# Earlier schedule for the second batch's token preparation and for the Winograd operand sums of batch 0, with fewer scratch buffers

A Trainium2 kernel in Tile, reviewed for correctness before it was run.

## The reference

~~~python
import numpy as np
import jax
import jax.numpy as jnp
def _softmax(x, axis=-1):
    return jax.nn.softmax(x, axis=axis)
def _gelu(x):
    return jax.nn.gelu(x, approximate=True)
def _silu(x):
    return jax.nn.silu(x)
def _sigmoid(x):
    return jax.nn.sigmoid(x)
def _layernorm(x, axis=-1, eps=1e-05):
    m = jnp.mean(x, axis=axis, keepdims=True)
    v = jnp.var(x, axis=axis, keepdims=True)
    return (x - m) / jnp.sqrt(v + eps)
def _scatter_add(tgt, idx, src, axis=0):
    return tgt.at[idx].add(src)
def _segment_sum(src, seg, n):
    return jax.ops.segment_sum(src, seg, n)
kernel_name = 'mk_cond_seq_d1_seqx_r2_8b4419'
def setup_inputs(seed: int=0):
    np.random.seed(seed)
    _w = jnp.asarray
    def _rec_inputs():
        import jax
        import jax.numpy as jnp
        _rk = jax.random.key(seed)
        x = -0.0003929 + 0.9999 * jax.random.normal(jax.random.fold_in(_rk, 1), (4, 1024, 512), jnp.float32)
        _lenS = 1024 - jax.random.randint(jax.random.fold_in(_rk, 7), (4,), 0, max(1, 1024 // 4) + 1, jnp.int32)
        _lenS2 = 1024 - jax.random.randint(jax.random.fold_in(_rk, 8), (4,), 0, max(1, 1024 // 4) + 1, jnp.int32)
        cond_256 = -0.0209273 + 1.04763 * jax.random.normal(jax.random.fold_in(_rk, 11), (4, 128), jnp.float32)
        return (x, cond_256)
    x, cond_256 = _rec_inputs()
    def _L0_cond_setup():
        import jax, jax.numpy as jnp
        import numpy as np
        EPS = 1e-06
        def act_quant(x):
            scale = 127.0 / jnp.clip(jnp.max(jnp.abs(x), axis=-1, keepdims=True), 1e-05, None)
            return jnp.clip(jnp.round(x * scale), -128.0, 127.0) / scale
        def weight_quant(w):
            scale = 1.0 / jnp.clip(jnp.mean(jnp.abs(w)), 1e-05, None)
            return jnp.clip(jnp.round(w * scale), -1.0, 1.0) / scale
        key = jax.random.key(seed)
        k0, k1, k2, k3, k4 = jax.random.split(key, 5)
        B, S, D, FF, C = (4, 2048, 512, 2048, 128)
        return {'x': jax.random.normal(k0, (B, S, D), jnp.float32), 'cond': jax.random.normal(k1, (B, C), jnp.float32), 'norm_w': jax.random.normal(k2, (D, C), jnp.float32) * 0.02, 'up_w': jax.random.normal(k3, (2 * FF, D), jnp.float32) * 0.02, 'down_w': jax.random.normal(k4, (D, FF), jnp.float32) * 0.02}
    _L0_cond_all = _L0_cond_setup()
    _L0_cond_in = {k: v for k, v in _L0_cond_all.items() if k in ('norm_w', 'up_w', 'down_w')}
    del _L0_cond_all
    return {'x': x, 'cond_256': cond_256, 'L0_cond_norm_w': _L0_cond_in['norm_w'], 'L0_cond_up_w': _L0_cond_in['up_w'], 'L0_cond_down_w': _L0_cond_in['down_w']}
def reference(x, cond_256, L0_cond_norm_w, L0_cond_up_w, L0_cond_down_w):
    import jax
    import jax.numpy as jnp
    def _L0_cond_ref(x, cond, norm_w, up_w, down_w):
        import jax, jax.numpy as jnp
        import numpy as np
        EPS = 1e-06
        def act_quant(x):
            scale = 127.0 / jnp.clip(jnp.max(jnp.abs(x), axis=-1, keepdims=True), 1e-05, None)
            return jnp.clip(jnp.round(x * scale), -128.0, 127.0) / scale
        def weight_quant(w):
            scale = 1.0 / jnp.clip(jnp.mean(jnp.abs(w)), 1e-05, None)
            return jnp.clip(jnp.round(w * scale), -1.0, 1.0) / scale
        scale = cond @ norm_w.T + 1.0
        ms = jnp.mean(x * x, axis=-1, keepdims=True)
        h = x * (scale[:, None, :] * jax.lax.rsqrt(ms + EPS))
        u = h @ up_w.T
        val, gate = jnp.split(u, 2, axis=-1)
        h = val * jax.nn.gelu(gate, approximate=False)
        hq = h + jax.lax.stop_gradient(act_quant(h) - h)
        wq = down_w + jax.lax.stop_gradient(weight_quant(down_w) - down_w)
        y = hq @ wq.T
        return y + x
    x = _L0_cond_ref(x, cond_256, L0_cond_norm_w, L0_cond_up_w, L0_cond_down_w)
    return x
_drawn_inputs = setup_inputs
def setup_inputs(seed=0):
    import zlib
    import numpy as np
    out = dict(_drawn_inputs(seed))
    spreads = {}
    factors = {}
    for name, (base, spread) in spreads.items():
        noise = np.random.default_rng([zlib.crc32(name.encode()), seed]).standard_normal(out[name].shape)
        drawn = base * np.exp(spread * noise) if base else spread * noise
        out[name] = jnp.asarray(drawn.astype(out[name].dtype))
    for name, factor in factors.items():
        out[name] = (out[name] * factor).astype(out[name].dtype)
    return out
~~~

## The kernel before

This version passed the check below.

Parts that the change does not touch are left out, as marked.

~~~python
from contextlib import ExitStack
from itertools import islice, zip_longest
import concourse.bass as bass
import concourse.tile as tile
from concourse import bass_isa, mybir
from concourse.masks import make_identity
from concourse._compat import with_exitstack
F32 = mybir.dt.float32
F16 = mybir.dt.float16
BF16 = mybir.dt.bfloat16
F8 = mybir.dt.float8e4
I32 = mybir.dt.int32
AF = mybir.ActivationFunctionType
ALU = mybir.AluOpType
AX = mybir.AxisListType
PSUM = bass.MemoryType.PSUM
P = 128
EXPONENT = 0x7F800000
MAGIC = 1.5 * 2.0**23
EPS = 1e-6
W_UP = 2.0**12
X_UP = 2.0**8
C_ALL = 7
PLACE = {4: 0, 5: 1, 6: 2, 2: 3, 3: 4, 0: 5, 1: 6}
Y_FROM, Y_TO = 3, 5
W_AT = {
# ... lines 27 to 39 left out
):
    nc = tc.nc
    PE, ACT, DVE, POOL, SP = nc.tensor, nc.scalar, nc.vector, nc.gpsimd, nc.sync
    B, S, D = x.shape
    C = cond.shape[1]
    FF = down_w.shape[1]
    TOK = 512
    HALF = D // 2
    NA = TOK // P
    NK = D // P
    NJ = FF // P
# ... lines 51 to 53 left out
    cpool = ctx.enter_context(tc.tile_pool(name="const", bufs=1))
    sm = ctx.enter_context(tc.tile_pool(name="small", bufs=2))
    wpool = ctx.enter_context(tc.tile_pool(name="work", bufs=2))
    psum = ctx.enter_context(tc.tile_pool(name="psum", bufs=2, space=PSUM))
    ident = cpool.tile([P, P], F32, name="ident")
    neghalf = cpool.tile([P, 4], F32, name="neghalf")
    DVE.memset(neghalf, -0.5)
    emask = cpool.tile([P, 2], I32, name="emask")
    DVE.memset(emask, EXPONENT)
    undo_up = cpool.tile([P, 2], F32, name="undo_up")
    DVE.memset(undo_up, 1.0 / W_UP)
    unmagic = cpool.tile([P, 1], F32, name="unmagic")
    DVE.memset(unmagic, -MAGIC)
    one = cpool.tile([P, 1], F32, name="one")
    DVE.memset(one, 1.0)
    ones = one.to_broadcast([P, P])
    R = cpool.tile([P, 2, NA * 2048], F32, name="R")
    M_AT = NA * C_ALL * HALF
    NSLOT = NJ + 2
    H = cpool.tile([P, NSLOT, 2, TOK], F32, name="H")
    wd = cpool.tile([P, 2, 4, NJ // 2, P], BF16, name="wd")
    wd8 = wd.bitcast(F8).rearrange("p c k j (o y) -> p c k j o y", y=2)
    SXY = cpool.tile([P, 2, 7, 2, HALF], F16, name="SXY")
# ... lines 77 to 79 left out
    for n in (1, 2, 4, 8, 16):
        DVE.tensor_scalar(col[:, n : 2 * n], col[:, :n], float(n), None, ALU.add)
    DVE.transpose(row, col)
    DVE.memset(ident, 0.0)
# ... lines 84 to 98 left out
    XP = R[:, 0, 0:4096].bitcast(F16)
    XP = XP.rearrange("p (l k t) -> p l k t", l=2, k=NK)
# ... lines 101 to 104 left out
    FAST = NJ - 2
# ... lines 106 to 118 left out
    def bank(tag, bufs, shape=None, name=None):
        return psum.tile(shape or [P, TOK], F32, name=name or tag, tag=tag, bufs=bufs)
    def po_bank(name, shape=None):
        return bank("po", 3, shape, name)
    scT = cpool.tile([P, NK, B], F32, name="scT")
    dx = cpool.tile([P, B], F32, name="dx")
    ux = cpool.tile([P, B], F32, name="ux")
# ... lines 126 to 142 left out
    def cond_scale_rest():
# ... lines 144 to 148 left out
        DVE.tensor_tensor(v, w, s, ALU.mult)
        DVE.tensor_reduce(scT[:, :, 1:].rearrange("p k b -> p b k"), v, AX.X, ALU.add)
    def cond_largest(b0, b1):
        v = scT[:, :, b0:b1]
        DVE.tensor_scalar(v, v, 1.0, None, ALU.add)
        mx = sm.tile([P, B], F32, name=f"mx_{b0}", tag="mx")[:, : b1 - b0]
        DVE.tensor_reduce(
# ... lines 156 to 162 left out
    def cond_range_steps(pm, b0, b1):
        n = b1 - b0
        dg = sm.tile([B, B], F32, name=f"dg_{b0}", tag="dg")[:n, :n]
        yield dg
        d4 = sm.tile([B, 1], F32, name=f"d4_{b0}", tag="d4")[:n]
# ... lines 168 to 189 left out
    def cond_rows():
        pr = po_bank("pr", [NK * B, P])
        PE.transpose(pr, scT.rearrange("p k b -> p (k b)"), ident)
        rows = sm.tile([NK * B, P], F32, name="rows", bufs=1)
        DVE.tensor_copy(rows, pr)
        SP.dma_start(out=rows_dram, in_=rows)
    def cond_load_scale(b):
        sc = wpool.tile([P, D], F32, name=f"sc_{b}", tag="sc", bufs=1)
        SP.dma_start(
            out=sc.rearrange("p (k q) -> p k q", k=NK),
            in_=rows_dram.rearrange("(k b) q -> b k q", b=B)[b].partition_broadcast(P),
        )
        return sc
    def cond_bring(b, sc):
        DVE.tensor_scalar(sc, sc, ux[:, b : b + 1], None, ALU.mult)
    sw = cpool.tile([P, NJ, 2], F32, name="sw")
    sg0 = sm.tile([P, NJ, 2], F32, name="sg_0", tag="sg")
    up_v = up_w.rearrange("(t j p) d -> j p t d", t=2, p=P)
    W_SLOT = {1: 12, 2: 13, 0: 14}
    W_EARLY = {3: 11, 4: 6, 5: 7, 6: 9, 7: 10, 8: 11}
    ROW_SLOT = {2: 16, 3: 8, 4: 15, 5: 16}
# ... lines 211 to 221 left out
    def w_largest(j, t0=0, t1=2):
        t = slice(t0, t1)
        am = sm.tile([P, 2], F32, name=f"wam_{j}_{t0}", tag="wam")[:, t]
        DVE.tensor_reduce(am, wn(j)[:, t], AX.X, ALU.max, apply_absolute_value=True)
        return am
    def w_factor_steps(j, am, t0=0, t1=2):
# ... lines 228 to 234 left out
        if j not in iv:
            iv[j] = sm.tile([P, 2], F32, name=f"iv_{j}", tag="iv", bufs=3)
# ... lines 237 to 250 left out
    ROWS = 2
    LATE = 6
    def w_scale(j, ts=(1, 0), eng=None):
        eng = eng or (ACT if j >= ROWS else POOL)
        for t in ts:
            w, r = wn(j)[:, t], iv[j][:, t : t + 1]
# ... lines 257 to 260 left out
    def w_turn(j, banks=None, ts=(1, 0)):
        if j not in pw:
            pw[j] = banks or [po_bank(f"pw_{j}_{t}") for t in (1, 0)]
        for t in ts:
# ... lines 265 to 272 left out
    def w_rows(j):
        v = H[:, ROW_SLOT.get(j, 15 + j % 2)].bitcast(F16).rearrange("p t d -> p (t d)")
        n = v.rearrange("p (n w f) -> p n w f", n=4, w=2)
        f = wn(j).rearrange("p t (n f) -> p (t n) f", n=2)
        c = slice(int(j >= FAST), 4)
        ACT.copy(n[:, c, 0], f[:, c])
        DVE.tensor_tensor(n[:, c, 1], f[:, c], n[:, c, 0], ALU.subtract)
        SP.dma_start_transpose(
            s_tile(j)[:, 3 + c.start : 7].rearrange("p n w (k f) -> p (n w k) f", k=2),
# ... lines 282 to 291 left out
    def w_low(j, ts=(1, 0)):
        gate, a21, a22 = a_parts(j)
        g, v = (p.rearrange("p (n f) -> p n f", n=2) for p in pw[j])
        if 1 in ts:
            DVE.tensor_tensor(gate[:, :, 1], g, gate[:, :, 0], ALU.subtract)
        if 0 in ts:
            DVE.tensor_tensor(a21[:, 1], v[:, 0], a21[:, 0], ALU.subtract)
            DVE.tensor_tensor(a22[:, 1], v[:, 1], a22[:, 0], ALU.subtract)
    def s_sums(j, eng=POOL):
        v = wn(j).rearrange("p t (n f) -> p t n f", n=2)
        a11, a12, a21, a22 = v[:, 1, 0], v[:, 1, 1], v[:, 0, 0], v[:, 0, 1]
        eng.tensor_tensor(sf[:, 0], a21, a22, ALU.add)
        eng.tensor_tensor(sf[:, 2], a11, a21, ALU.subtract)
        eng.tensor_tensor(sf[:, 1], sf[:, 0], a11, ALU.subtract)
        eng.tensor_tensor(sf[:, 3], a12, sf[:, 1], ALU.subtract)
    s_rows = {}
    def s_parts(j):
        if j >= FAST:
            if j not in s_rows:
                s_rows[j] = [
                    wpool.tile([P, 2, 2, HALF], F16, name=f"s_rows_{j}_{n}", tag="xr") for n in range(2)
# ... lines 313 to 320 left out
    def s_low(j, eng):
        for s, f in s_parts(j):
            eng.tensor_tensor(s[:, :, 1], f, s[:, :, 0], ALU.subtract)
    def s_spill(j):
        def out(c0, c1, v):
# ... lines 326 to 330 left out
        if j < ROWS:
            out(0, C_ALL, s)
            return
        if j >= FAST:
            for n in range(2):
                v = s_rows[j][n].rearrange("p c w f -> p (c w f)")
# ... lines 337 to 345 left out
        out(3, 4, A21[:, j % 3 : j % 3 + 1])
    def s_load(g, c0, c1, turn=False):
        s, d = s_tile(g)[:, c0:c1], s_dram[g % NJ, :, c0 * 2 * HALF : c1 * 2 * HALF]
        if turn:
            SP.dma_start_transpose(s.rearrange("p c w (k f) -> p (c w k) f", k=2), d)
        else:
# ... lines 352 to 360 left out
    wmean = cpool.tile([P, 1], F32, name="wmean")
    wsc = cpool.tile([P, 1], F32, name="wsc")
    wsum = cpool.tile([P, 2 * NK], F32, name="wsum")
    HF = FF // 2
    ND = 2 * NK
# ... lines 366 to 372 left out
    def d_sum(n):
        jk = wpool.tile([P, HF], BF16, name=f"djk_{n}", tag="gm", bufs=1)
        ACT.activation(jk, d_part(n), AF.Abs, accum_out=wsum[:, n : n + 1])
    def d_total():
        part = sm.tile([P, 1], F32, name="wpart", bufs=1)
        DVE.tensor_reduce(part, wsum, AX.X, ALU.add)
        return part
    def d_mean(part):
# ... lines 381 to 386 left out
    def d_fetch(n):
        v = wpool.tile([P, HF], F32, name=f"dn_{n}", tag=("xn", "xt", "nx")[n % 3], bufs=1)
# ... lines 389 to 393 left out
    def d_sign(n):
        y = n % 2
        if y == 0:
            tn[n // 2] = wpool.tile([P, HF], BF16, name=f"tn_{n}", tag="xr")
# ... lines 398 to 404 left out
    D_SUMS = [("T1", "B12", "B11"), ("T2", "B22", "T1"), ("T3", "B22", "B12"), ("T4", "B21", "T2")]
    def d_sums(ns):
        for n, c in [(n, c) for n in ns for c in range(2)]:
            o, m, l = (w_block(name) for name in D_SUMS[n])
            DVE.tensor_tensor(o[:, c], m[:, c], l[:, c], ALU.subtract, saturate=False)
    def rsqrt(ssq, rs, eng=POOL):
        eng.tensor_scalar(ssq, ssq, 1.0 / D, EPS, ALU.mult, ALU.add)
        POOL.tensor_tensor(rs, ssq, neghalf[:, : rs.shape[-1]], ALU.pow)
    class Tokens:
        def __init__(self, b, a, at=None, nx_at=None):
            self.b, self.a = b, a
            if at is None:
                if b == 1 and a % 2:
                    v = wpool.tile([P, 2 * TOK], F32, name=f"xa_{b}_{a}", tag="am", bufs=1)
                    self.xn = v.rearrange("p (h d) -> p h d", h=2)
                else:
                    self.xn = wpool.tile([P, 2, D], F32, name=f"xn_{b}_{a}", tag="xn", bufs=1)
                self.xt = wpool.tile([P, 4, HALF], F32, name=f"xt_{b}_{a}", tag="xt", bufs=1)
# ... lines 423 to 429 left out
        def norm(self):
            b, a = self.b, self.a
            jk = self.xt.rearrange("p (h n) d -> p h (n d)", h=2)
            ssq = sm.tile([P, 2], F32, name=f"ssq_{b}_{a}", tag="ssq")
            self.rs = sm.tile([P, 2], F32, name=f"rs_{b}_{a}", tag="rs")
# ... lines 435 to 438 left out
            rsqrt(ssq, self.rs)
        def scale(self, sc):
            xn, xt = self.xn, self.xt
            for h in range(2):
                r = self.rs[:, h : h + 1]
                if self.b == 1:
                    DVE.scalar_tensor_tensor(xn[:, h], xn[:, h], r, sc, ALU.mult, ALU.mult)
                else:
                    ACT.activation(xn[:, h], xn[:, h], AF.Copy, scale=r)
                    POOL.tensor_tensor(xn[:, h], xn[:, h], sc, ALU.mult)
            if self.b > 1:
                self.sums()
        def sums(self):
            xn, xt = self.xn, self.xt
            b11, b21 = xn[:, 0, :HALF], xn[:, 0, HALF:]
            b12, b22 = xn[:, 1, :HALF], xn[:, 1, HALF:]
            POOL.tensor_tensor(xt[:, 3], b22, b12, ALU.subtract)
            POOL.tensor_tensor(xt[:, 1], b12, b11, ALU.subtract)
            POOL.tensor_tensor(xt[:, 2], xt[:, 3], b11, ALU.add)
            POOL.tensor_tensor(xt[:, 0], b21, xt[:, 2], ALU.subtract)
        def parts(self):
            nx = self.nx
# ... lines 461 to 465 left out
        def high(self):
            if self.nx_at is None:
                self.nx = wpool.tile(
# ... lines 469 to 477 left out
        def low(self, eng):
            for n, f in self.parts():
                eng.tensor_tensor(n[:, :, 1], f, n[:, :, 0], ALU.subtract)
        def turn(self):
            SP.dma_start_transpose(
                t_view(self.b)[:, self.a].rearrange("p c l k t -> p (c l k) t"),
                self.nx.rearrange("p c l d -> p (c l d)"),
            )
    TERMS = [(w, 1 - w, k) for w in (1, 0) for k in range(2)] + [(0, 0, k) for k in range(2)]
    FIRST = {0: (0, 0), 1: (2, 0), 2: (2, 1)}
    def operand(b, c, l, k):
        if b:
            return t_view(b)[:, :, c, l, k, :]
        if c in FIRST:
            k0, h = FIRST[c]
            v = XP[:, l, k0 + k, h * TOK : (h + 1) * TOK]
        else:
            v = T0[:, c - 3, l, k]
        return v.rearrange("p (a t) -> p a t", t=P)
    def product(c, g, ps, start, stop):
        s = s_tile(g)[:, PLACE[c]]
        s = s.rearrange("p w (k f) -> p w k f", k=2)
        o = ps.rearrange("p (a t) -> p a t", t=P)
        for n, (w, l, k) in enumerate(TERMS):
            PE.matmul(
                o, s[:, w, k, :], operand(g // NJ, c, l, k),
                start=start and n == 0, stop=stop and n == len(TERMS) - 1,
                skip_group_check=True,
            )
    def plain(j, t, h, ps):
        gate, a21, a22 = a_parts(j)
        a = [gate[:, 0], gate[:, 1]] if t else [a21, a22]
        a = [v.rearrange("p w (k f) -> p w k f", k=2) for v in a]
        terms = [(w, 1 - w, k) for k in range(NK) for w in (1, 0)]
        high = [(0, 0, k) for k in range(NK)]
        terms = high + terms if j < 2 else terms + high
        for n, (w, l, k) in enumerate(terms):
            PE.matmul(
                ps, a[k // 2][:, w, k % 2, :], XP[:, l, k, h * TOK : (h + 1) * TOK],
                start=n == 0, stop=n == len(terms) - 1,
            )
    TMP = [R[:, 1, n : n + 2 * TOK].rearrange("p (k t) -> p k t", k=2) for n in (7168, 5376, 3584)]
    TMP.append(H[:, 15])
    def t0_whole(m, k0, h, eng=DVE):
        v = XP[:, :, k0 : k0 + 2, h * TOK : (h + 1) * TOK]
        eng.tensor_tensor(TMP[m], v[:, 0], v[:, 1], ALU.add)
    def t0_sum(o, m, l, op, eng=DVE):
        eng.tensor_tensor(TMP[o], TMP[m], TMP[l], op)
    def t0_high(o, c):
        ACT.copy(T0[:, c, 0], TMP[o])
    def t0_low(o, c, eng=DVE):
        eng.tensor_tensor(T0[:, c, 1], TMP[o], T0[:, c, 0], ALU.subtract)
    sg = {0: sg0}
    def gains(b):
        sg[b] = sm.tile([P, NJ, 2], F32, name=f"sg_{b}", tag="sg")
        DVE.tensor_scalar(sg[b], sw, dx[:, b : b + 1], None, ALU.mult)
    def gain(g, t):
        return sg[g // NJ][:, g % NJ, t : t + 1]
    def h_half(g, h):
        return h_slots(g)[:, 0, h]
    def nothing():
        pass
    WHOLE = 6
    def plain_half(j, h, between=nothing):
        whole = j == WHOLE
        tag = ("po", 3) if whole else ("A", 2) if h or j == 1 else ("B", 1)
        pg = bank(*tag, name=f"pg_{j}_{h}")
        plain(j, 1, h, pg)
        t1 = wpool.tile([P, TOK], F32, name=f"g_{j}_{h}", tag="t1")
        ACT.activation(t1, pg, AF.Gelu, scale=gain(j, 1))
        between()
        pv = bank(*(("po", 3) if whole and not h else ("E", 2)), name=f"pv_{j}_{h}")
        plain(j, 0, h, pv)
        DVE.scalar_tensor_tensor(h_half(j, h), pv, gain(j, 0), t1, ALU.mult, ALU.mult)
    def plain_first(between):
        ps = {1: bank("B", 1, name="pg_0_0"), 0: bank("A", 2, name="pv_0_0")}
        gate, a21, a22 = a_parts(0)
# ... lines 555 to 558 left out
        for n, (t, w, l, k) in enumerate(order):
# ... lines 560 to 563 left out
            PE.matmul(
                ps[t], a[:, w, k % 2, :], XP[:, l, k, :TOK],
                start=w + l + k == 0, stop=l == 1 and k == NK - 1,
            )
        t1 = wpool.tile([P, TOK], F32, name="g_0_0", tag="t1")
# ... lines 569 to 573 left out
    ):
        up = g < B * NJ
        prev = live.pop(g - 1, None)
        def first_value():
            product(5, g, cur["A"], False, True)
            cur["t2"] = wpool.tile([P, TOK], F32, name=f"t2_{g}", tag="t2")
            ACT.copy(cur["t2"], cur["A"])
        if up:
# ... lines 582 to 589 left out
            cur["v"] = wpool.tile([P, TOK], F32, name=f"v_{g}", tag="v")
            ACT.copy(cur["v"], cur["E"])
            if not prev:
                first_value()
            product(1, g, pb, False, True)
            cur["t1"] = wpool.tile([P, TOK], F32, name=f"t1_{g}", tag="t1")
# ... lines 596 to 601 left out
        x()
        if up and prev:
            first_value()
        mid[0]()
        y()
        if prev:
            product(2, g - 1, prev["E"], False, True)
            DVE.tensor_tensor(prev["t2"], prev["E"], prev["t2"], ALU.add)
        mid[1]()
        if prev:
            ACT.activation(prev["t2"], prev["t2"], AF.Gelu, scale=gain(g - 1, 1))
        if up:
            product(6, g, cur["A"], False, True)
            DVE.tensor_tensor(cur["v"], cur["A"], cur["v"], ALU.add)
        mid[2]()
        if prev:
# ... lines 618 to 622 left out
    def pair_max(b, i, h):
# ... lines 624 to 628 left out
        def largest():
            gm.append(wpool.tile([P, TOK], F32, name=f"gm_{b}_{i}_{h}", tag="gm", bufs=1))
            DVE.tensor_reduce(gm[0], v, AX.X, ALU.max, apply_absolute_value=True)
        return [largest, lambda: DVE.tensor_tensor(m, m, gm[0], ALU.max)]
    ready = sm.tile([P, 1], F32, name="ready", bufs=1)
    DVE.memset(ready, 0.0)
    def get_ready():
        POOL.partition_all_reduce(ready, ready, P, bass_isa.ReduceOp.max)
    def am_tile(b):
        return wpool.tile([P, 2 * TOK], F32, name=f"am_{b}", tag="am", bufs=1)
    def token_max(b, h, am):
        c = slice(h * TOK, (h + 1) * TOK)
        POOL.partition_all_reduce(am[:, c], m_view(b, h), P, bass_isa.ReduceOp.max)
    def token_scale(h, am):
        c = slice(h * TOK, (h + 1) * TOK)
# ... lines 644 to 651 left out
    FOLD = 16
    def token_row(h, am):
        few = sm.tile([P, TOK // FOLD], F32, name=f"few_{h}", tag="few")[:FOLD]
# ... lines 655 to 657 left out
    def token_fold(h, few):
        row = wpool.tile([P, TOK], F32, name=f"row_{h}", tag="gm", bufs=1)[0:1]
# ... lines 660 to 663 left out
    def token_spread(b, h, row, am):
        c = slice(h * TOK, (h + 1) * TOK)
        POOL.partition_broadcast(am[:, c], row, P)
        SP.dma_start(out=am_dram[b : b + 1, c], in_=row)
    def token_turn(b, am, h0=0, h1=2):
# ... lines 669 to 686 left out
    def quant_round(b, i, h):
        v, q = grid_of(b, i, h)
        DVE.tensor_scalar(q, by_tile(v), MAGIC, MAGIC, ALU.add, ALU.subtract)
    def quant_up(b, i, h):
        v, _ = grid_of(b, i, h)
# ... lines 692 to 698 left out
    def down_load(b, h, a):
        xr = wpool.tile([P, D], F32, name=f"xr_{b}_{h}_{a}", tag="xr")
# ... lines 701 to 712 left out
    def down_end(b, h, a, po, xr, dq, c=slice(None), eng=SP):
        n = h * NA + a
        DVE.scalar_tensor_tensor(xr, po, dq[:, n : n + 1], xr, ALU.mult, ALU.add)
        eng.dma_start(out=of[rows_of(b, h, a), c], in_=xr)
    class Pair:
# ... lines 718 to 724 left out
        def sum1(self, place):
            self.s[1] = place.bitcast(BF16)
            DVE.tensor_tensor(self.s[1], self.part(1, 0), self.part(1, 1), ALU.add)
        def sums(self, place2=None, place4=None):
            a11, a12, a21 = self.part(0, 0), self.part(0, 1), self.part(1, 0)
            self.s[2] = place2.bitcast(F16) if place2 is not None else self.part(0, 0, F16)
            self.s[4] = place4.bitcast(F16) if place4 is not None else self.part(0, 1, F16)
            DVE.tensor_tensor(a21, a11, a21, ALU.subtract)
            DVE.tensor_tensor(self.s[2], self.s[1], a11, ALU.subtract)
            DVE.tensor_tensor(self.s[4], a12, self.s[2], ALU.subtract)
            self.s[3] = a21
        def product(self, w, name, bank, half, start, stop):
# ... lines 737 to 739 left out
            for j in range(n):
                m, po = t[:, :, j], bank[:, half * HALF : (half + 1) * HALF]
                po = po.rearrange("p (c o) -> p c o", c=2)
                PE.matmul(
                    po, w[:, j], m, start=start and j == 0, stop=stop and j == n - 1,
                    skip_group_check=True,
                )
# ... lines 747 to 772 left out
        def onto(self, h, v, c):
            n = h * NA + self.a
            xr = self.xrs[h][:, c]
            DVE.scalar_tensor_tensor(xr, v, self.dq[:, n : n + 1], xr, ALU.mult, ALU.add)
    ctx.enter_context(tc.manual_schedule())
    start_t = sm.tile([P, 1], F32, name="start_t", bufs=1)
    eps = sm.tile([P, 1], F32, name="eps", bufs=1)
# ... lines 780 to 789 left out
    ssq0 = sm.tile([P, 8], F32, name="ssq0", bufs=1)
    rs0 = sm.tile([P, 8], F32, name="rs0", bufs=1)
# ... lines 792 to 797 left out
    def rsqrt_root(n, m):
        z = sm.tile([P, m], F32, name=f"newton_{n}", bufs=1)
        ACT.activation(z, ssq0[:, n : n + m], AF.Sqrt, scale=1.0 / D, bias=eps)
        return z
    def rsqrt_steps(n, m, z):
        t, y = ssq0[:, n : n + m], rs0[:, n : n + m]
        ms = sm.tile([P, m], F32, name=f"mean_sq_{n}", bufs=1)
        DVE.reciprocal(y, z)
        yield
        DVE.tensor_scalar(ms, t, 1.0 / D, EPS, ALU.mult, ALU.add)
        yield
        DVE.tensor_tensor(z, y, y, ALU.mult)
        yield
        DVE.scalar_tensor_tensor(z, z, -0.5, ms, ALU.mult, ALU.mult)
        yield
        DVE.scalar_tensor_tensor(y, z, 1.5, y, ALU.add, ALU.mult)
    def first_scale(n, eng):
        r = rs0[:, n : n + 1]
# ... lines 816 to 826 left out
    def first_low(h, k, pt, eng=DVE):
        c = slice(h * TOK, (h + 1) * TOK)
        eng.scalar_tensor_tensor(
            XP[:, 1, k, c], pt, scT[:, k, 0:1], XP[:, 0, k, c], ALU.mult, ALU.subtract
        )
    def keep_warm(n):
# ... lines 833 to 890 left out
    w_scale(1, (0,))
    first_low(0, 0, ptx[0])
    def second_part():
        w_turn(0, ts=(0,))
        w_high(0, (0,))
        w_low(0, (0,))
        w_scale(1, (1,))
        first_sum(6)
        first_sum(7)
        first_low(0, 1, ptx[1])
        first_low(0, 2, ptx[2])
        rsqrt(ssq0[:, 4:8], rs0[:, 4:8], DVE)
        first_low(0, 3, ptx[3])
        ACT.activation(start_t, neghalf[:, 0:1], AF.Gelu)
    D_SUM = {0: (4, 5), 1: (6, 7), 2: (2, 3), 3: (0, 1)}
    D_LATE = [
        ((0, "x"), d_sign, 1), ((0, "x"), d_round, 2), ((0, "y"), d_sign, 2),
        ((1, "x"), d_round, 3), ((1, "x"), d_sign, 3),
        ((2, "x"), d_round, 4), ((2, "x"), d_sign, 4), ((2, "y"), d_round, 5),
        ((3, "x"), d_sign, 5), ((3, "x"), d_round, 6), ((3, "y"), d_sign, 6),
        ((4, "x"), d_round, 7), ((4, "x"), d_sign, 7),
    ]
    D_MOVES = {
        1: ((d_turn, 0), (d_fetch, 4), (d_fetch, 5)),
        2: ((d_turn, 1), (d_fetch, 6)),
        3: ((d_turn, 2), (d_fetch, 7)),
        5: ((d_turn, 3),),
    }
    T0_STEPS = {
        (4, 0): [lambda: t0_whole(0, 0, 0), lambda: t0_whole(1, 0, 1)],
        (4, 1): [lambda: t0_sum(2, 1, 0, ALU.subtract)],
        (5, 0): [lambda: t0_high(2, 1)],
        (6, 0): [lambda: t0_low(2, 1)],
        (6, 1): [lambda: t0_whole(2, 2, 1, POOL)],
        (7, 1): [lambda: t0_sum(1, 2, 1, ALU.subtract)],
        (8, 0): [lambda: t0_high(1, 3)],
        (9, 0): [lambda: t0_low(1, 3)],
        (9, 1): [lambda: t0_sum(0, 1, 0, ALU.add)],
        (10, 0): [lambda: t0_high(0, 2)],
        (11, 1): [lambda: t0_low(0, 2)],
        (13, 0): [lambda: t0_whole(3, 2, 0, POOL)],
    }
    D_MEAN = 4
    TOKENS = {6: 0, 8: 1, 10: 2, 12: 3}
    LARGEST = {
        4: ((0, 0), (0, 1)), 5: ((1, 0), (1, 1)), 8: ((2, 0), (2, 1)), 10: ((3, 0), (3, 1)),
        14: ((4, 0), (4, 1), (5, 0), (5, 1)), 15: ((6, 0), (6, 1)),
    }
    toks = {}
    def largest(j):
        for i, h in LARGEST.get(j, ()):
            for f in pair_max(0, i, h):
                f()
    def next_tokens(j):
        if j in TOKENS:
            toks[j] = toks[j + 1] = Tokens(1, TOKENS[j])
            toks[j].load()
    def s_all(j):
        s_high(j)
        s_low(j, POOL)
        s_spill(j)
    def first_batch(j, sc):
        if j + 2 <= LATE:
            w_load(j + 4)
        if j >= 4:
            next_tokens(j + 2)
        t = toks.get(j)
        odd = t is not None and j not in TOKENS
        ahead = j + 2 >= FAST
        n = j + 2
        rows = LATE <= n < NJ
        if j + 1 < LATE:
            s_sums(j + 1)
        elif rows:
            s_sums(n, DVE if n > FAST else POOL)
        if j + 3 < NJ:
            w_range(j + 3)
            w_gain(j + 3)
        if j == D_MEAN:
            part = d_total()
        plain_half(j, 0)
        largest(j)
        for f in T0_STEPS.get((j, 0), ()):
            f()
        if n < LATE:
            w_scale(n)
            w_rows(n)
        if j + 1 < LATE:
            s_all(j + 1)
        if j + 2 == FAST:
            s_all(FAST)
        if j == 12:
            d_fetch(0)
        if t and not odd:
            t.norm()
        if t and not odd:
            t.scale(sc)
            t.sums()
        if j + 2 > LATE and j + 5 < NJ:
            w_load(j + 5)
        if odd:
            t.high()
            t.low(DVE)
        if odd and j + 2 <= FAST:
            t.turn()
        plain_half(j, 1)
        for f in T0_STEPS.get((j, 1), ()):
            f()
        if j + 2 > FAST:
            s_all(j + 2)
            if odd:
                t.turn()
        if j == 3:
            pd = cond_spread(dg, 1, B, "po")
            cond_undo(pd, 1, B)
            cond_rows()
        if j == D_MEAN:
            d_mean(part)
        own = rows and j + 1 >= LATE and not ahead
        rows = rows and not ahead
        def next_rows():
            if LATE <= j + 3 < NJ:
                w_scale(j + 3)
                w_rows(j + 3)
        if odd:
            next_rows()
        if own:
            s_high(n)
            s_low(n, POOL)
        if not odd:
            next_rows()
        if own:
            s_spill(n)
        elif rows:
            s_sums(n)
            s_all(n)
            w_load(j + 5)
        for n in D_SUM.get(j, ()):
            d_sum(n)
        if j == NJ - 3:
            d_fetch(1)
            s_load_x(NJ)
            s_load_y(NJ)
            d_fetch(2)
    def first_fast(j):
        last = j == NJ - 1
        def x():
            if last:
                d_sign(0)
            else:
                t0_sum(3, 3, 0, ALU.subtract)
        def y():
            if last:
                d_round(1)
            else:
                t0_high(3, 0)
                d_round(0)
        def z():
            if not last:
                t0_low(3, 0)
            largest(j)
        slot(j, x, y, z)
        if last:
            s_load_x(j + 2)
            d_fetch(3)
    def second_slot():
        w_turn(1)
        w_high(1)
        first_scale(4, ACT)
        first_scale(5, DVE)
        w_low(1)
    def other_half():
        ptx = [po_bank(f"ptx_1_{k}") for k in range(3)] + [bank("A", 2, name="ptx_1_3")]
        for n in range(NA, 2 * NA):
            first_turn(n, ptx)
        for k in range(NK):
            first_high(1, k, ptx[k])
            first_low(1, k, ptx[k])
    plain_first({6: second_part, 16: second_slot})
    w_load(3)
    for n in range(4, ND):
        d_load(n)
    for n in (2, 3):
        d_load(n)
    first_scale(6, ACT)
    first_scale(7, DVE)
    w_range(2)
    w_gain(2)
    plain_half(1, 0, other_half)
    w_load(4)
    w_load(5)
    s_sums(0)
    w_scale(2)
    w_range(3)
    w_gain(3)
    w_rows(2)
    s_all(0)
    s_sums(1)
    plain_half(0, 1)
    w_scale(3)
    cond_scale_rest()
    mx = cond_largest(1, B)
    w_rows(3)
    s_all(1)
    s_sums(2)
    plain_half(1, 1)
    w_range(4)
    w_gain(4)
    w_scale(4)
    for n in D_SUM[0]:
        d_sum(n)
    plain_half(2, 0)
    pm = cond_over(mx, 1, B, "po")
    w_load(6)
    for n in (0, 1):
        d_load(n)
    w_range(5)
    w_gain(5)
    dg = cond_range(pm, 1, B)
    w_rows(4)
    s_all(2)
    s_sums(3)
    for n in D_SUM[1]:
        d_sum(n)
    plain_half(2, 1)
    s_all(3)
    for n in D_SUM[2]:
        d_sum(n)
    for j in range(3, FAST):
        if j == 5:
            sc = cond_load_scale(1)
        if j == 6:
            cond_bring(1, sc)
        first_batch(j, sc if j >= 5 else None)
    for j in range(FAST, NJ):
        first_fast(j)
    PIECES = [
        (0, 0), (0, 1), (1, 0), (1, 1), (2, 0), (2, 1), (3, 1), (4, 1), (5, 1), (6, 1), (7, 1),
        (3, 0), (4, 0), (5, 0), (6, 0), (7, 0),
    ]
    BY_VECTOR = {(0, 0), (0, 1), (1, 0), (4, 0), (6, 0), (7, 0), (7, 1)}
    DOWN = {10: 0, 11: 1, 12: 2, 13: 3}
    SLOT_US = 9.07
    PAIR_US = 6.2 - 5.1
    D_SUM_AT = {(1, 9): ((0,), (2,)), (1, 10): ((1, 3), ())}
    D_SUM_US = 2.3
    OWN_US = 3.0
    class Filler:
        def __init__(self):
            self.items = []
        def add(self, slot, cost, f, due=None):
            self.items.append((slot, cost, f, due))
        def run(self, now, budget):
            n = 0
            while n < len(self.items):
                slot, cost, f, due = self.items[n]
                assert due is None or now <= due, (now, due)
                if slot > now or (cost > budget and due != now):
                    n += 1
                    if slot <= now:
                        break
                    continue
                del self.items[n]
                budget -= cost
                f(now)
            return budget
    AFTER = {"x": "y", "y": "z"}
    def after(now, n=1):
# ... lines 1159 to 1162 left out
    def add_pair(dve, act, b, i, h, at, then=None):
        steps = pair_max(b, i, h)
        for n, f in enumerate(steps):
            def go(now, f=f, last=n == len(steps) - 1):
                f()
                if last and then:
                    then(now)
            dve.add(at, 1.25 if n == 0 else 0.72, go)
    def add_pieces(dve, act, b, s, pieces, at):
        for i, h in pieces:
            slot = min(2 * i + 2, min(DOWN) - (2 if h else 1))
            def go(now, i=i, h=h, slot=slot):
# ... lines 1175 to 1177 left out
                else:
                    act.add(after(now), 1.05, lambda now: quant_up(b, i, h), (slot, "y"))
                    act.add(after(now), 1.05, lambda now: quant_down(b, i, h), (slot, "y"))
            cost = 1.29 + (0.8 if (i, h) in BY_VECTOR else 0)
            dve.add(at, cost, go, (slot, "z" if (i, h) in BY_VECTOR else "x"))
    spare = []
    def old_places(a):
        if a == 0:
            v = wpool.tile([P, 2, D], F32, name="sq_0", tag="xn", bufs=1)
            u = wpool.tile([P, 4, HALF], F32, name="sr_0", tag="xt", bufs=1)
            u = u.rearrange("p n d -> p (n d)")
            spare.append(u[:, D:])
            return v[:, 0], v[:, 1], u[:, :D]
        if a == 1:
            v = wpool.tile([P, C_ALL, 2, HALF], F16, name="sq_1", tag="nx", bufs=1)
            v = v.rearrange("p c l d -> p (c l d)").bitcast(F32)
            return [v[:, n * D : (n + 1) * D] for n in range(3)]
        v = h_slots(B * NJ, 2).rearrange("p s h t -> p (s h) t")
        spare.append(v[:, 3])
        return [v[:, n] for n in range(3)]
    state = {}
    for b in range(1, B):
# ... lines 1200 to 1202 left out
        dq = state[b - 1] = sm.tile([P, 2 * NA], F32, name=f"dq_{b}", tag="dq")
        if b == 1:
            for at, f, n in D_LATE:
                act.add(at, 1.1, lambda now, f=f, n=n: f(n))
        last_pair = NJ // 2 - 1
        for h in range(2):
# ... lines 1209 to 1212 left out
        for h in range(2):
            for cost, f in token_scale(h, am):
                dve.add((1, "x"), cost, lambda now, f=f: f())
        add_pieces(dve, act, b - 1, am, PIECES, (2, "x"))
        for i in range(NJ // 2 - 1):
# ... lines 1218 to 1221 left out
        if b + 1 < B:
            sc = cond_load_scale(b + 1)
            bring = lambda b=b, sc=sc: cond_bring(b + 1, sc)
            steps[1, "z"] = [(bring, (0.4, 0))]
            p0 = b * NJ + 12
# ... lines 1227 to 1232 left out
            for a, (at, nx_at, places) in enumerate(plan):
# ... lines 1234 to 1236 left out
                fs = [
                    make,
                    lambda a=a: toks[a].norm(),
                    lambda a=a, sc=sc: toks[a].scale(sc),
                    lambda a=a: toks[a].high(),
                    lambda a=a: toks[a].low(DVE),
                    lambda a=a: toks[a].turn(),
                ]
                costs = ((0, 0), (0, 1.6), (0, 1.5), (0, 2.1), (2.6, 0), (0, 0))
                for place, f, c in zip(places, fs, costs):
                    steps.setdefault(place, []).append((f, c))
        for j in range(NJ):
            g = b * NJ + j
            down = b + 1 < B and j in DOWN
            if down:
                pair, a = pairs[j], DOWN[j]
                xrs = [down_load(b - 1, h, a) for h in range(2)]
            early_sums, late_sums = D_SUM_AT.get((b, j), ((), ()))
            left = SLOT_US + PAIR_US * down - OWN_US + 0.4
            more = D_SUM_US * len(late_sums) + 0.7 * (j + 1 == min(DOWN) and b + 1 < B)
            left -= D_SUM_US * len(early_sums) + more
            mine = {p: [sum(c[e] for _, c in steps.get((j, p), ())) for e in range(2)] for p in "xyz"}
# ... lines 1259 to 1276 left out
            def next_pair():
                if b + 1 < B and j + 1 in DOWN:
                    pairs[j + 1] = Pair(b - 1, DOWN[j + 1])
                    pairs[j + 1].sum1(h_slots(g + 1)[:, 0, 0])
# ... lines 1281 to 1292 left out
            def loads():
# ... lines 1294 to 1298 left out
                if NJ + 1 <= g + 1 < B * NJ:
                    s_load_y(g + 1)
            if b + 1 == B and j in DOWN and DOWN[j] < 3:
                pairs[DOWN[j]] = Pair(b - 1, DOWN[j])
                places = old_places(DOWN[j])
# ... lines 1304 to 1311 left out
            if j == NJ - 1:
                get_ready()
            elif b == 1 and j == 0:
                get_ready()
            slot(g, lambda: run("x"), lambda: run("y"), lambda: run("z"), early, mid)
            if not down:
                loads()
        assert not act.items and not dve.items, (b, dve.items, act.items)
    b = B - 1
    am = am_tile(b)
    dq = sm.tile([P, 2 * NA], F32, name="dq_end", tag="dq")
    last = NJ // 2 - 1
    XO = SXY.rearrange("p s c w f -> p (s c w f)").bitcast(F32)
    OLD_AT = {(0, 1): 1792, (1, 1): 2304, (0, 2): 2816, (1, 2): 0, (0, 3): 512}
# ... lines 1326 to 1334 left out
    old = [pairs[a] for a in range(3)] + [Pair(b - 1, 3)]
    spare.append(XO[:, 1024 : 1024 + D])
    def old_banks(a):
        if a % 2 == 0:
# ... lines 1339 to 1350 left out
    def half_max(h):
        for f in pair_max(b, last, h):
            f()
        token_max(b, h, am)
# ... lines 1355 to 1376 left out
    XR = R[:, (b - 1) % 2, 0 : 2 * NA * D].rearrange("p (n d) -> p n d", d=D)
# ... lines 1378 to 1411 left out
    for h in range(2):
# ... lines 1413 to 1429 left out
        if h == 0:
            bring_dq.append(token_undo(b, dq, 1, 2))
        bring_dq[h]()
        for a in range(NA):
# ... lines 1434 to 1440 left out
_INS = ["x", "cond_256", "L0_cond_norm_w", "L0_cond_up_w", "L0_cond_down_w"]
_OUTS = [((4, 1024, 512), "float32")]
def kernel(**inputs):
# ... lines 1444 to 1450 left out
    for name in _INS:
        a = _np.ascontiguousarray(inputs[name])
        arrays[f"in_{name}_dram"] = a
        args.append(nc.dram_tensor(f"in_{name}_dram", a.shape, _mybir.dt.from_np(a.dtype), kind="ExternalInput").ap())
    for i, (shape, dtype) in enumerate(_OUTS):
        dt = _mybir.dt.from_np(_np.dtype(dtype))
        args.append(nc.dram_tensor(f"out_{i}_dram", shape, dt, kind="ExternalOutput").ap())
# ... lines 1458 to 1463 left out
~~~

## The change

The change relieves the last trips of the first batch. Token tiles of batch 1 are loaded, normalised and transposed one trip earlier, and the row maxima are spread over more trips. The batch-0 operand sums finish by trip 13, so the first fast slot no longer carries them. The fourth scratch view `H[:, 15]` is dropped, and the last sum reuses `TMP[1]` once its old value is spent.

~~~diff
--- before.py
+++ after.py
@@ -516,9 +516,8 @@
                 ps, a[k // 2][:, w, k % 2, :], XP[:, l, k, h * TOK : (h + 1) * TOK],
                 start=n == 0, stop=n == len(terms) - 1,
             )
     TMP = [R[:, 1, n : n + 2 * TOK].rearrange("p (k t) -> p k t", k=2) for n in (7168, 5376, 3584)]
-    TMP.append(H[:, 15])
     def t0_whole(m, k0, h, eng=DVE):
         v = XP[:, :, k0 : k0 + 2, h * TOK : (h + 1) * TOK]
         eng.tensor_tensor(TMP[m], v[:, 0], v[:, 1], ALU.add)
     def t0_sum(o, m, l, op, eng=DVE):
@@ -921,21 +920,23 @@
         (4, 1): [lambda: t0_sum(2, 1, 0, ALU.subtract)],
         (5, 0): [lambda: t0_high(2, 1)],
         (6, 0): [lambda: t0_low(2, 1)],
         (6, 1): [lambda: t0_whole(2, 2, 1, POOL)],
-        (7, 1): [lambda: t0_sum(1, 2, 1, ALU.subtract)],
-        (8, 0): [lambda: t0_high(1, 3)],
-        (9, 0): [lambda: t0_low(1, 3)],
-        (9, 1): [lambda: t0_sum(0, 1, 0, ALU.add)],
-        (10, 0): [lambda: t0_high(0, 2)],
+        (8, 0): [lambda: t0_sum(1, 2, 1, ALU.subtract)],
+        (8, 1): [lambda: t0_high(1, 3)],
+        (9, 1): [lambda: t0_low(1, 3)],
+        (10, 0): [lambda: t0_sum(0, 1, 0, ALU.add)],
+        (10, 1): [lambda: t0_high(0, 2), lambda: t0_whole(1, 2, 0, POOL)],
         (11, 1): [lambda: t0_low(0, 2)],
-        (13, 0): [lambda: t0_whole(3, 2, 0, POOL)],
+        (12, 0): [lambda: t0_sum(1, 1, 0, ALU.subtract)],
+        (12, 1): [lambda: t0_high(1, 0)],
+        (13, 0): [lambda: t0_low(1, 0)],
     }
     D_MEAN = 4
-    TOKENS = {6: 0, 8: 1, 10: 2, 12: 3}
+    TOKENS = {5: 0, 7: 1, 9: 2, 11: 3}
     LARGEST = {
-        4: ((0, 0), (0, 1)), 5: ((1, 0), (1, 1)), 8: ((2, 0), (2, 1)), 10: ((3, 0), (3, 1)),
-        14: ((4, 0), (4, 1), (5, 0), (5, 1)), 15: ((6, 0), (6, 1)),
+        4: ((0, 0), (0, 1)), 5: ((1, 0), (1, 1)), 7: ((2, 0), (2, 1)), 9: ((3, 0), (3, 1)),
+        11: ((4, 0), (4, 1)), 13: ((5, 0), (5, 1)), 15: ((6, 0), (6, 1)),
     }
     toks = {}
     def largest(j):
         for i, h in LARGEST.get(j, ()):
@@ -951,9 +952,9 @@
         s_spill(j)
     def first_batch(j, sc):
         if j + 2 <= LATE:
             w_load(j + 4)
-        if j >= 4:
+        if j >= 3:
             next_tokens(j + 2)
         t = toks.get(j)
         odd = t is not None and j not in TOKENS
         ahead = j + 2 >= FAST
@@ -990,17 +991,15 @@
             w_load(j + 5)
         if odd:
             t.high()
             t.low(DVE)
-        if odd and j + 2 <= FAST:
+        if odd:
             t.turn()
         plain_half(j, 1)
         for f in T0_STEPS.get((j, 1), ()):
             f()
         if j + 2 > FAST:
             s_all(j + 2)
-            if odd:
-                t.turn()
         if j == 3:
             pd = cond_spread(dg, 1, B, "po")
             cond_undo(pd, 1, B)
             cond_rows()
@@ -1036,19 +1035,14 @@
         last = j == NJ - 1
         def x():
             if last:
                 d_sign(0)
-            else:
-                t0_sum(3, 3, 0, ALU.subtract)
         def y():
             if last:
                 d_round(1)
             else:
-                t0_high(3, 0)
                 d_round(0)
         def z():
-            if not last:
-                t0_low(3, 0)
             largest(j)
         slot(j, x, y, z)
         if last:
             s_load_x(j + 2)
@@ -1116,13 +1110,13 @@
     s_all(3)
     for n in D_SUM[2]:
         d_sum(n)
     for j in range(3, FAST):
+        if j == 4:
+            sc = cond_load_scale(1)
         if j == 5:
-            sc = cond_load_scale(1)
-        if j == 6:
             cond_bring(1, sc)
-        first_batch(j, sc if j >= 5 else None)
+        first_batch(j, sc if j >= 4 else None)
     for j in range(FAST, NJ):
         first_fast(j)
     PIECES = [
         (0, 0), (0, 1), (1, 0), (1, 1), (2, 0), (2, 1), (3, 1), (4, 1), (5, 1), (6, 1), (7, 1),
~~~

## The check

The check is the build for the chip, then a run in the instruction-level simulator with its race detector on. The run must end, and the outputs must be finite and agree with the reference within bounds. The ways it can end:

A. it passes
B. a data race: two accesses to the same memory (SBUF, PSUM or DRAM) that nothing orders, a PSUM bank conflict among them
C. a semaphore race: a wait that different increments can meet, or an increment or clear that is not ordered with a wait and can change what the wait sees
D. deadlock or hang: instructions wait on each other for ever, whether the build finds the cycle, the simulator stops, or the run times out
E. NaN or inf turns up in an output or on the way
F. wrong values: finite, but they differ from the reference by more than the check allows
G. a read of memory that was never written or still holds another tile's data, or an access out of bounds
H. the build refuses the kernel: no space, an operand or instruction that the hardware rules do not allow, or a check of the builder such as low-precision accumulation
I. the chip stops the program with an error

## The review, before the run

**Sizes.** NJ = 16, FAST = 14, NA = 4, HALF = 256, C_ALL = 7. `first_batch` runs for j = 3..13 and `first_fast` for 14 and 15.

**Algebra of the T0 steps.**
- (4,0): TMP0 = B11, TMP1 = B12. (4,1): TMP2 = T1, split at (5,0) and (6,0).
- (6,1): TMP2 = B22. (8,0): TMP1 = B22 − B12, high at (8,1), low at (9,1).
- (10,0): TMP0 = T2. (10,1): high of T2, and TMP1 = B21.
- (12,0): TMP1 = B21 − T2. (12,1): `t0_high(1, 0)`. (13,0): `t0_low(1, 0)`.

As a list of sums this is right. No TMP is overwritten by another T0 step before its last read.

**Who else writes the TMP bytes (least trusted).** The views start at 7168, 5376 and 3584 in `R[:, 1]`, each 1024 words long. `M_AT = NA * C_ALL * HALF` = 7168, so `t_view(1)` fills words 0..7168 of that half. One token tile takes 7·2·2·128 fp16 = 1792 words. The body of `t_view` is not shown, but the offsets are exact multiples of 1792: 3584 = 2·1792 and 5376 = 3·1792. So TMP2 lies in tile a=2, TMP1 in tile a=3, and TMP0 in the maxima area.

**When the tiles are written.** `t.turn()` transposes into `t_view(1)[:, a]` on trips where `odd` holds. With `TOKENS = {5: 0, 7: 1, 9: 2, 11: 3}` those trips are 6, 8, 10 and 12.
- a=0 and a=1 touch words 0..3584 only, so they are safe.
- a=2 turns at j=10. TMP2 is last read at (8,0), so it is safe.
- a=3 turns at j=12. TMP1 is live from (10,1) to (13,0).

In `first_batch(12)` the order is: `plain_half(12, 0)`, the (12,0) sum that makes T4, then `t.high()`, `t.low(DVE)`, `t.turn()`, then `plain_half(12, 1)`, then `t0_high(1, 0)`. The transpose replaces words 5376..7168 before either reader of T4 runs. In the old version TMP1 was last read at (9,1), a=3 turned at the end of trip 13, and T4 lived in `H[:, 15]`. That separation is gone.

**Form of the failure.** R is one tile, and Tile orders the sum, the DMA and the later read in program order. That means no race and no stale-tile read. `t0_high` reads pairs of fp16 as fp32.

TMP1 covers c=0..3 of the transposed tile, in alternating 128-word runs of high and low parts. With X_UP = 2^8, a high part near 2^7 has fp16 exponent field 22. Read as fp32 its exponent field is 176..183, about 2^49 to 2^56. Casting that to fp16 in `T0[:, 0, 0]` overflows to inf, unless the cast saturates. `t0_low` then subtracts inf. Low-part runs read as about 2^-31 and become zero.

So T0 tokens 0..127 and 256..383 hold infinities, and the others hold zeros. `product(3, g, ...)` for g = 14 and 15 sums ±inf over the contraction. The NaN passes through quantisation and the down product into batch 0. If the cast saturates, the values are finite but grossly wrong.

**Checked and found safe.**
- `sc`: `cond_rows()` runs at j=3, the load at j=4, `cond_bring` before trip 5, and the first `t.scale(sc)` at j=5.
- `next_tokens(j + 2)` at j=3 creates a=0. The guard `j >= 3` fits.
- LARGEST: pairs 2..6 are taken at 7, 9, 11, 13 and 15, after both halves of their slots exist. Pairs 0 and 1 are unchanged.
- Pool tags: `d_fetch(0)` (xn) at 12 and `d_fetch(1)` (xt) at the end of 13 follow the last token uses, with more room than before.
- Removing TMP[3]: no remaining step uses index 3 as a TMP. `t0_high(1, 3)` uses 3 as a T0 index.
- PSUM banks, matmul flags and semaphore counts are untouched.

Remaining doubts are the hidden place of `T0[:, 0]`, now written two trips earlier, and fp16 saturation.

Chances: A 7%, B 3%, C 1%, D 3%, E 56%, F 26%, G 2%, H 1%, I 1%.
Forecast: E.

## The result

The version produced NaN or inf.

~~~text
NonfiniteError: wd_80 has 64164 nonfinite elements, 48.9532470703125%
~~~

## The repair

A later version passed the same check. Against the failing version:

~~~diff
--- before.py
+++ after.py
@@ -920,22 +920,21 @@
         (4, 1): [lambda: t0_sum(2, 1, 0, ALU.subtract)],
         (5, 0): [lambda: t0_high(2, 1)],
         (6, 0): [lambda: t0_low(2, 1)],
         (6, 1): [lambda: t0_whole(2, 2, 1, POOL)],
         (8, 0): [lambda: t0_sum(1, 2, 1, ALU.subtract)],
         (8, 1): [lambda: t0_high(1, 3)],
         (9, 1): [lambda: t0_low(1, 3)],
         (10, 0): [lambda: t0_sum(0, 1, 0, ALU.add)],
         (10, 1): [lambda: t0_high(0, 2), lambda: t0_whole(1, 2, 0, POOL)],
-        (11, 1): [lambda: t0_low(0, 2)],
-        (12, 0): [lambda: t0_sum(1, 1, 0, ALU.subtract)],
-        (12, 1): [lambda: t0_high(1, 0)],
-        (13, 0): [lambda: t0_low(1, 0)],
+        (11, 0): [lambda: t0_low(0, 2)],
+        (11, 1): [lambda: t0_sum(1, 1, 0, ALU.subtract)],
+        (12, 0): [lambda: t0_high(1, 0), lambda: t0_low(1, 0)],
     }
     D_MEAN = 4
     TOKENS = {5: 0, 7: 1, 9: 2, 11: 3}
     LARGEST = {
         4: ((0, 0), (0, 1)), 5: ((1, 0), (1, 1)), 7: ((2, 0), (2, 1)), 9: ((3, 0), (3, 1)),
         11: ((4, 0), (4, 1)), 13: ((5, 0), (5, 1)), 15: ((6, 0), (6, 1)),
     }
     toks = {}
     def largest(j):
~~~

## Why

**The fault.** The fourth operand sum of batch 0 was moved from `H[:, 15]` into `TMP[1]`. Those bytes are also the home of batch 1's fourth token tile, and the tile arrives between the sum and its two readers.

`TMP[1]` is `R[:, 1, 5376:6400]`, in fp32 words. `M_AT = NA * C_ALL * HALF` is 4·7·256 = 7168, and one token tile of fp16 takes 7·2·2·128·2 bytes = 1792 words. With tiles stored in order, tile a=3 covers words 5376 to 7168. The body of `t_view` is left out; the offset 5376 = 3·1792 and the repair both support this layout.

**Order of events.** `TOKENS = {5: 0, 7: 1, 9: 2, 11: 3}` gives `toks[11] = toks[12]` = tile 3, so `odd` holds for it at j=12. `first_batch(12)` then emits:
- `plain_half(12, 0)`, then the (12, 0) step `t0_sum(1, 1, 0, ALU.subtract)`, which writes the sum;
- `t.high()`, `t.low(DVE)`, `t.turn()`, whose transpose overwrites it;
- `plain_half(12, 1)`, then `t0_high(1, 0)`, which reads transposed fp16 pairs as fp32.

`t0_low(1, 0)` follows at (13, 0). The accesses are ordered, so no race is reported. The order itself is wrong.

**The message.** 64164 at 48.9532470703125% means 131072 elements, or 128 × 1024. `T0[:, c, 0]` holds 2·512 = 1024 per partition. All of T0, 4·2·2·512 fp16, is 16384 bytes, exactly the size of `wd`. T0's definition is left out, but it most likely lies in that tile.

The 1024 words of `TMP[1]` are eight runs of 128, alternately high and low parts. A low-part pair read as fp32 is tiny and stays finite in fp16, as zero or close to it. A high-part pair overflows fp16 once the upper element has magnitude about 7.5 or more: exponent field 17 and top mantissa bits 7 give 17·8 + 7 = 143, or 2^16. The high runs hold 65536 words, and 64164 of them, 97.9%, are nonfinite. The remaining 2.1% fits values with a spread near 2^8, the value of `X_UP`.

**The repair.** The decisive line is `(12, 0): [lambda: t0_high(1, 0), lambda: t0_low(1, 0)],`. Steps of (12, 0) run before `t.turn()`, so both readers finish with `TMP[1]` before the transpose may write it. This is a cure, not a silenced check.

Moving the sum to (11, 1) puts it ahead of them. Sum, high and low all in (12, 0) would satisfy the same order (not run). Moving `t0_low(0, 2)` to (11, 0) has nothing to do with the fault: it reads `TMP[0]`, at 7168 and above.

Removing the guard `j + 2 <= FAST` around `t.turn()` did not cause it either. The odd trips are now 6, 8, 10 and 12, and all satisfy the old condition. What moved the transpose was the new `TOKENS`.

**Not settled.** The message does not name the instruction. `t0_high(1, 0)` comes first in code; `t0_low` would write infinities too.

## On a chip

A chip would do harm as well, because the code orders the transpose before the reads, so `T0[:, 0]` would be built from another batch's fp16 pairs. Whether that yields infinities or saturated values in the ScalarE fp16 copy is not shown for a chip; the operands are wrong either way. This rests on the code.

## The review in hindsight

The forecast was right in letter and cause. The deciding step was setting the offset 5376 = 3·1792 against the trip on which tile 3 turns: "TMP1 is live from (10,1) to (13,0)" beside "a=3 turns at j=12". Listing the order inside `first_batch(12)` then showed the transpose between the sum and its readers.

The step from wrong values to E also held. Reading high-part pairs as fp32 predicts overflow in about half the elements, and the run shows 48.95%.

Two details were looser. The text followed NaN through quantisation and the down product, while the run stopped at a tile named `wd_80`, by its size most likely T0 itself. It also left the place of `T0[:, 0]` as a doubt, where the byte count of T0 equals that of `wd`. Neither affects the verdict.

## What to carry to other kernels

When a change drops a scratch buffer and reuses an aliased view, write down for each trip the interval from the first write to the last read, then list every other writer of those bytes by offset. Do it again whenever a schedule table shifts, since here a transpose moved one trip earlier and the last read of `TMP[1]` moved later, from (9, 1) to (13, 0). Ordered accesses in the wrong order raise no race report. A nonfinite count can be divided by its percentage to give the size of the view, and so narrow down the write.
